# A change to a kernel

A Trainium2 kernel in Tile for eight cores. Each change is traced through the code before it is run; then its result is given, and at the end why.

## The inputs

From the reference program:

~~~python
kernel_name = 'mk_adaln_d1_jaxref_r8_2581e8'
~~~

The reference program's inputs, by name, type and shape, before any split over the cores:

~~~text
L0_attn_x: bfloat16 [16, 512, 128]
L0_attn_Wq: bfloat16 [128, 128]
L0_attn_bq: bfloat16 [128]
L0_attn_Wk: bfloat16 [128, 128]
L0_attn_bk: bfloat16 [128]
L0_attn_Wv: bfloat16 [128, 128]
L0_attn_bv: bfloat16 [128]
L0_attn_Wo: bfloat16 [128, 128]
L0_attn_bo: bfloat16 [128]
L0_attn_ln_g: bfloat16 [128]
L0_attn_ln_b: bfloat16 [128]
L0_ffn_router_w: bfloat16 [128, 8]
L0_ffn_w_in: bfloat16 [8, 128, 128]
L0_ffn_b_in: bfloat16 [8, 128]
L0_ffn_w_out: bfloat16 [8, 128, 128]
L0_ffn_b_out: bfloat16 [8, 128]
L0_c: bfloat16 [16, 128]
L0_wmod: bfloat16 [128, 768]
~~~

## The kernel

This version passes the check below.

~~~python
from concourse import mybir
from concourse.libnrt import (
    PhysicalAddress,
    get_dma_mask_from_physical,
    logical_to_physical_core_id,
)
F32 = mybir.dt.float32
BF16 = mybir.dt.bfloat16
ACT = mybir.ActivationFunctionType
ALU = mybir.AluOpType
AX = mybir.AxisListType
ENG = mybir.EngineType
N_CORES = 8
S = 2
P = 128
J = 4
JH = 2
C = 128
H = 16
D = 8
E = 8
T = J * P
EPS = 1e-5
BROW = 32
ORDER = """
loads constants:0 first_norm cmat::p yz0_0:0:_ xn0_3::p xn0_0::v xn0_1::v qb0:1:_ bn1b::v mod:2:_ bqcol::p xn0_2::v
wTa:3:_ mean1::v T0:4:_ modc::a wTac::a gas::v qb1:5:_ sbb::v xz1::p gaa::v rl1_::a hT0::v vb0:2:_ wTb:3:_ rstd1::a
yz1_0:6:_ gcol::v xn1_3::v kT0:4:_ wTbc::a xn1_2::v q0::_ gab::p xn1_0::v xn1_1::p v0::_ kmax0::v qT0:3:_ vc0::a
vb1:7:_ gcm::p qmax0::v T1:4:_ kn0:2:_ hT1::v kk0::_ nqb0::p wo2:1:_ ga::v xz0::v ek0::a q1::_ gbp::p spr0::_
wog1::a qmax1::v kT1:4:_ eqT0::a st0:2:_ v1::_ kmax1::v nqb1::p wog0::a qT1:5:_ vc1::a den0:3:_ sT0::v wo3:1:_
spr1::_ ld0::a wo3c::v kn1:7:_ rd0::a eqT1::a kk1::_ rdb0::p kd0:3:_ m0:1:_ ek1::a rk0::v bi:2:_ den1:3:_ rdm0:5:_
mst0::a bic::v kd1:7:_ st1:2:_ eqn0::v ld1::a yz1_1:4:_ gb:1:_ sT1::v rd1::a oc0:5:_ rk1::v rdb1::v gbc::a m1:7:_
bp:2:_ sq0::a rdm1:3:_ wos0_4::v bos1::p bpc::v mst1::a bos0::p eqn1::v var0:5:_ bpr0::_ xa0:2:_ wos1_6::v rl0::a
wos1_4::p xb0::_ bpr1::_ rs0::a wos1_2::v oc1:5:_ rr0:7:_ wos1_0::p wos0_2::v sq1::a xa1:3:_ eqr0::v xb1::_
wos0_6::p var1:5:_ ys0_0::_ rl1::a xc0::_ wos0_0::p rs1::a sqx0::a rr1:5:_ eqr1::v varx0:7:_ xcc0::v rlx0::a xc1::_
rsx0::a ys1_0::_ ys1_1::_ table::a xcc1::v rrx0:7:_ h2T0::v l0:7:_ hid6:2:_ sqx1::a top0::v hid1:5:_ gelu6::a
hid2:1:_ d0::v varx1:3:_ sel0::v th0::a vex1::v hid4:7:_ gelu1::a powx1::p ea0::v hid0:3:_ eb0::v hid7:2:_ gelu4::a
ec0::v hid5:5:_ sm0::v se0::v gelu0::a rsm0::v rrx1:7:_ gates0::v gelu5::a h2T1::v gT0:3:_ l1:7:_ gelu2::a gTc0::v
hid10:5:_ top1::v gd5_1::_ gr1:3:_ gd3_1::p gelu7::a hid12:1:_ d1::v gate1::v gd4_1::_ yb0_0::_ gd2_1::p th1::a
gelu12_1::a gr0:2:_ ea1::v sel1::v gd7_1::_ hid11:3:_ eb1::v gd6_1::p gelu10::a ya1_0::_ gate0::v hid3:7:_
gelu12_0::a ec1::v ya0_0::_ sm1::v se1::v gelu3::a hid14:5:_ rsm1::v gates1::v hid9:1:_ gate5::v gelu14_1::a gT1:2:_
gate3::v ya5_0::_ gelu9::a gTc1::v gr8:7:_ gate4::v ya3_0::_ gelu14_0::a gd14_1::_ gd10_1::p yb1_1::_ gate2::v
hid8:1:_ gelu11::a gd11_1::_ gate7::v ya4_0::_ gd15_1::p ya2_0::_ gate6::v gelu8::a ya7_0::_ gd13_1::_ gd12_1::p
ya6_0::_ gate8::v gr9:3:_ yk0_0::a hid13:1:_ gate9::v ya8_1::_ yd0_0::_ yk0_1::a hid15:7:_ gate14_0::v gelu13_1::a
yb1_0::_ yd0_1::_ gate10::v ya9_0::_ ya14_0::_ gelu15_0::a ya9_1::_ gate11::v ya10_1::_ gelu13_0::a ya10_0::_
gate15_0::v ya8_0::_ ya11_1::_ gate12_0::v gelu15_1::a ya11_0::_ gate13_0::v ya15_0::_ ya12_0::_ gate12_1::v
ya13_0::_ gate13_1::v ya12_1::_ gate15_1::v yk1_0::a ya13_1::_ gate14_1::v ya15_1::_ yd1_0::a ya14_1::_ yk1_1::a
yd1_1::a
"""
def input_shard_spec():
    mesh = ("core_a", "core_b", "hbm")
    return {"L0_attn_x": (mesh, None, None), "L0_c": (mesh, None)}
def kernel(tc, ins, outs):
    nc = tc.nc
    out = outs[0]
    pe, act, dve, pool_e, sp = nc.tensor, nc.scalar, nc.vector, nc.gpsimd, nc.sync
    with (
        tc.tile_pool(name="sb", bufs=1) as sb,
        tc.tile_pool(name="work", bufs=2) as wk,
        tc.tile_pool(name="hbuf", bufs=16) as hb,
        tc.psum_pool(name="ps", bufs=1) as ps,
    ):
        order = [(o.split(":") + ["", ""])[:3] for o in ORDER.split()]
        names = {o[0] for o in order}
        y_last = {}
        for o in order:
            if o[0][:2] in ("ys", "yb", "ya"):
                i, h = map(int, o[0][2:].split("_"))
                y_last[i // E if o[0][1] == "a" else i, h] = o[0]
        here = ["", ""]
        def bank(name, shape=(P, 512), dt=F32):
            return ps.tile(list(shape), dt, name=name, tag=f"bank{here[0]}")
        def evac(out_, in_, scale=None, bias=None):
            if here[1] == "a":
                if scale is None and bias is None:
                    act.copy(out=out_, in_=in_)
                elif bias is None:
                    act.activation(out=out_, in_=in_, func=ACT.Copy, scale=scale)
                else:
                    act.activation(out=out_, in_=in_, func=ACT.Identity, bias=bias, scale=1.0 if scale is None else scale)
            elif scale is None and bias is None:
                dve.tensor_copy(out=out_, in_=in_)
            elif scale is None:
                dve.tensor_scalar(out=out_, in0=in_, scalar1=bias, scalar2=None, op0=ALU.add)
            elif bias is None:
                dve.tensor_scalar(out=out_, in0=in_, scalar1=scale, scalar2=None, op0=ALU.mult)
            else:
                dve.tensor_scalar(out=out_, in0=in_, scalar1=scale, scalar2=bias, op0=ALU.mult, op1=ALU.add)
        def vec():
            return pool_e if here[1] == "p" else dve
        def flat(ap):
            return ap.rearrange("p j t -> p (j t)")
        def col(n):
            return ins[n].rearrange("(c o) -> c o", o=1)
        x_sb = sb.tile([P, S, J, C], BF16, name="x_sb")
        wnat = sb.tile([P, 4, C], BF16, name="wnat")
        colb = sb.tile([P, 16], BF16, name="colb")
        cT = sb.tile([P, S], BF16, name="cT")
        wmod = sb.tile([P, 6 * C], BF16, name="wmod")
        rw = sb.tile([P, E], BF16, name="rw")
        w_in = sb.tile([P, E, C], BF16, name="w_in")
        w_out = sb.tile([P, E, C], BF16, name="w_out")
        b_out = sb.tile([E, C], BF16, name="b_out")
        land = sb.tile([P, N_CORES, S, J, C], BF16, name="land")
        ci = sb.tile([P, 2, P], BF16, name="ci")
        cmat, ident = ci[:, 0, :], ci[:, 1, :]
        eps = sb.tile([P, 1], F32, name="eps")
        ones = sb.tile([P, S], BF16, name="ones")
        inv_c = sb.tile([P, P], BF16, name="inv_c")
        headones = sb.tile([P, H], BF16, name="headones")
        mask = sb.tile([P, H, D], BF16, name="mask")
        maskf = mask[:].rearrange("p h d -> p (h d)")
        zeros = sb.tile([P, P], BF16, name="zeros")
        ident4 = ident.unsqueeze(1).to_broadcast([P, J, P])
        zeros4 = zeros[:].unsqueeze(1).to_broadcast([P, J, P])
        nqm = [sb.tile([P, J, H], BF16, name=f"nqm{s}") for s in range(S)]
        vs = [sb.tile([P, J, C], BF16, name=f"v{s}") for s in range(S)]
        gates = [sb.tile([P, J, P], BF16, name=f"gates{s}") for s in range(S)]
        bo_s = sb.tile([P, S, C], BF16, name="bo_s")
        xn = [sb.tile([P, J, C], BF16, name=f"xn{s}") for s in range(S)]
        cm = sb.tile([P, S], F32, name="cm")
        sil = sb.tile([P, S], F32, name="sil")
        sc = sb.tile([P, 2, S], BF16, name="sc")
        modc = sb.tile([P, 6, S], F32, name="modc")
        sa_c, ca_c, ga_c, sb_c, cb_c = (modc[:, i, :] for i in range(5))
        cols = sb.tile([P, 16], F32, name="cols")
        g_c, bq_c = cols[:, 10:11], cols[:, 12:13]
        nmr = sb.tile([P, S, J], F32, name="nmr")
        wT = sb.tile([P, 4, C], BF16, name="wT")
        WK, WQ, WV, WO = (wT[:, i, :] for i in range(4))
        gag = sb.tile([P, 2, S], F32, name="gag")
        gac, gbc = gag[:, 0, :], gag[:, 1, :]
        gt = sb.tile([P, 2, S], F32, name="gt")
        gs = sb.tile([P, 2, S], F32, name="gs")
        gbp = sb.tile([P, 2, S], BF16, name="gbp")
        wog = sb.tile([P, S, C], BF16, name="wog")
        gcm = sb.tile([P, C], BF16, name="gcm")
        rhsM = sb.tile([P, S, 2, C], BF16, name="rhsM")
        bpb = sb.tile([P, S], BF16, name="bpb")
        xz = [sb.tile([P, J, C], BF16, name=f"xz{s}") for s in range(S)]
        grow = sb.tile([P, S, C], F32, name="grow")
        wo_s = sb.tile([P, S, E, C], BF16, name="wo_s")
        sbb = sb.tile([P, S], BF16, name="sbb")
        b_in_s = sb.tile([P, E, S], F32, name="b_in_s")
        eqr = [sb.tile([P, J, P], BF16, name=f"eqr{s}") for s in range(S)]
        mst = [sb.tile([P, 3, C], BF16, name=f"mst{s}") for s in range(S)]
        h2T = [sb.tile([P, J, P], BF16, name=f"h2T{s}") for s in range(S)]
        gT = [sb.tile([P, J, P], BF16, name=f"gT{s}") for s in range(S)]
        g_sb = [sb.tile([P, E, T], BF16, name=f"g_sb{s}") for s in range(S)]
        y_sb = [[sb.tile([P, JH, C], BF16, name=f"y{s}_{h}") for h in range(2)] for s in range(S)]
        dst = out.rearrange("(r s) (p h j) c -> s h p r j c", s=S, h=2, j=JH)
        ln1 = [None] * S
        mhalf = sb.tile([P, J], F32, name="mhalf")
        parts = {}
        def add(name, fn, *args):
            assert name not in parts
            parts[name] = (fn, args)
        def loads():
            x_in = ins["L0_attn_x"]
            sp.dma_start(out=x_sb[:, 0], in_=x_in[0].rearrange("(p j) c -> p j c", j=J))
            act.dma_start(out=cT[:], in_=ins["L0_c"].rearrange("s c -> c s"))
            act.dma_start(out=wmod[:], in_=ins["L0_wmod"][:, :])
            sp.dma_start(out=x_sb[:, 1], in_=x_in[1].rearrange("(p j) c -> p j c", j=J))
            sp.dma_start(out=wnat[:, 0, :], in_=ins["L0_attn_Wk"][:, :])
            sp.dma_start(out=wnat[:, 1, :], in_=ins["L0_attn_Wq"][:, :])
            sp.dma_start(out=colb[:, 12:13], in_=col("L0_attn_bq"))
            sp.dma_start(out=wnat[:, 2, :], in_=ins["L0_attn_Wv"][:, :])
            sp.dma_start(out=wnat[:, 3, :], in_=ins["L0_attn_Wo"][:, :])
            sp.dma_start(out=colb[:, 13:14], in_=col("L0_attn_bv"))
            sp.dma_start(out=colb[:, 10:11], in_=col("L0_attn_ln_g"))
            sp.dma_start(out=colb[:, 11:12], in_=col("L0_attn_ln_b"))
            sp.dma_start(out=colb[:, 14:15], in_=col("L0_attn_bo"))
            sp.dma_start(out=w_out[:], in_=ins["L0_ffn_w_out"].rearrange("e h d -> h e d"))
            sp.dma_start(out=b_out[:], in_=ins["L0_ffn_b_out"][:, :])
            sp.dma_start(out=w_in[:], in_=ins["L0_ffn_w_in"].rearrange("e d h -> d e h"))
            sp.dma_start(out=rw[:], in_=ins["L0_ffn_router_w"][:, :])
            sp.dma_start(out=colb[:, 0:8], in_=ins["L0_ffn_b_in"].rearrange("e h -> h e"))
        def constants():
            dve.memset(zeros[:], 0.0)
            dve.memset(ident, 1.0)
            dve.memset(headones[:], 1.0)
            dve.memset(eps[:], EPS)
            dve.memset(mhalf[:], -0.5)
            dve.memset(ones[:], 1.0)
            dve.memset(inv_c[:], 1.0 / C)
            for s in range(S):
                dve.memset(gates[s][:], 0.0)
                dve.memset(gates[s][:, :, BROW : BROW + 1], 1.0)
            dve.memset(bo_s[:], 0.0)
            pool_e.affine_select(out=ident, in_=ident, pattern=[[-1, P]], compare_op=ALU.is_equal,
                                 fill=0.0, base=0, channel_multiplier=1)
            pool_e.affine_select(out=headones[:], in_=headones[:], pattern=[[-D, H]], compare_op=ALU.is_ge,
                                 fill=0.0, base=0, channel_multiplier=1)
            pool_e.affine_select(out=headones[:], in_=headones[:], pattern=[[D, H]], compare_op=ALU.is_ge,
                                 fill=0.0, base=D - 1, channel_multiplier=-1)
            pool_e.tensor_copy(out=mask[:], in_=headones[:].unsqueeze(2).to_broadcast([P, H, D]))
            warm_ps = bank("warm_ps")
            for _ in range(8):
                pe.matmul(warm_ps[:], lhsT=zeros[:], rhs=zeros4, start=True, stop=True)
        def centring():
            pool_e.tensor_tensor(out=cmat, in0=ident, in1=inv_c[:], op=ALU.subtract)
        def stats1(s, j0, j1):
            if j0 == 0:
                ln1[s] = (wk.tile([P, J, 6], F32, name="st"), wk.tile([P, J, 2], F32, name="mv"),
                          wk.tile([P, J], F32, name="rstd"))
            for j in range(j0, j1):
                dve.bn_stats(out=ln1[s][0][:, j, :], in_=x_sb[:, s, j, :])
        def mean1(s):
            for j in range(J):
                dve.bn_aggr(out=ln1[s][1][:, j, :], in_=ln1[s][0][:, j, :])
        def log_var1(s):
            _, mv, rstd = ln1[s]
            act.activation(out=rstd[:], in_=mv[:, :, 1], func=ACT.Ln, bias=eps[:])
        def rstd1(s):
            _, mv, rstd = ln1[s]
            act.activation(out=rstd[:], in_=rstd[:], func=ACT.Exp, scale=-0.5)
        def shift1(s):
            _, mv, rstd = ln1[s]
            vec().scalar_tensor_tensor(out=nmr[:, s, :], in0=mv[:, :, 0], scalar=-1.0, in1=rstd[:], op0=ALU.mult, op1=ALU.mult)
        def norm1(s, j):
            _, mv, rstd = ln1[s]
            if here[1] == "a":
                act.activation(out=xn[s][:, j, :], in_=x_sb[:, s, j, :], func=ACT.Identity, bias=nmr[:, s, j : j + 1],
                               scale=rstd[:, j : j + 1])
            else:
                vec().tensor_scalar(out=xn[s][:, j, :], in0=x_sb[:, s, j, :], scalar1=mv[:, j, 0:1],
                                    scalar2=rstd[:, j : j + 1], op0=ALU.subtract, op1=ALU.mult)
        def first_norm():
            pool_e.tensor_scalar(out=cm[:], in0=cT[:], scalar1=-80.0, scalar2=None, op0=ALU.max)
            stats1(0, 0, 4)
            mean1(0)
            act.activation(out=cm[:], in_=cm[:], func=ACT.Exp, scale=-1.0)
            act.activation(out=cm[:], in_=cm[:], func=ACT.Ln, bias=1.0)
            act.activation(out=cm[:], in_=cm[:], func=ACT.Exp, scale=-1.0)
            log_var1(0)
            rstd1(0)
            stats1(1, 0, 2)
            dve.tensor_tensor(out=sc[:, 0, :], in0=cm[:], in1=cT[:], op=ALU.mult)
            dve.tensor_tensor(out=sil[:], in0=cm[:], in1=cT[:], op=ALU.mult)
            dve.tensor_tensor(out=sc[:, 1, :], in0=sil[:], in1=sc[:, 0, :], op=ALU.subtract)
        wT_ps = {}
        def turn_weights(i0, i1):
            wT_ps[i0] = bank("wT_ps", (P, i1 - i0, C), BF16)
            for i in range(i0, i1):
                pe.transpose(wT_ps[i0][:, i - i0, :], wnat[:, i, :], ident)
        def keep_weights(i0, i1):
            evac(wT[:, i0:i1, :], wT_ps[i0][:])
        def modulation():
            mod_ps = bank("mod_ps", (P, 6, S))
            for blk in range(6):
                for part in range(2):
                    pe.matmul(mod_ps[:, blk, :], lhsT=wmod[:, blk * C : (blk + 1) * C], rhs=sc[:, part, :],
                              start=part == 0, stop=part == 1 and blk % 3 != 1)
                if blk % 3 == 1:
                    pe.matmul(mod_ps[:, blk, :], lhsT=ident, rhs=ones[:], start=False, stop=True)
            v["mod"] = mod_ps
        def keep_modulation():
            evac(modc[:], v["mod"][:])
        v = {}
        gg = modc[:, 2::3, :]
        def keep_sb():
            vec().tensor_copy(out=sbb[:], in_=sb_c)
        def guard_a():
            vec().scalar_tensor_tensor(out=gt[:], in0=gg, scalar=-1.0, in1=gg, op0=ALU.mult, op1=ALU.max)
        def guard_s():
            vec().tensor_scalar(out=gs[:], in0=gg, scalar1=0.0, scalar2=2.0, op0=ALU.is_ge, op1=ALU.mult)
        def guard_b():
            vec().tensor_scalar(out=gt[:], in0=gt[:], scalar1=0.25, scalar2=None, op0=ALU.max)
        def guard_c():
            vec().scalar_tensor_tensor(out=gag[:], in0=gs[:], scalar=-1.0, in1=gt[:], op0=ALU.add, op1=ALU.mult)
        def split_gb():
            vec().tensor_copy(out=gbp[:, 0, :], in_=gbc)
            vec().tensor_tensor(out=gbp[:, 1, :], in0=gbc, in1=gbp[:, 0, :], op=ALU.subtract)
        def centred_scale():
            vec().tensor_scalar(out=gcm[:], in0=cmat, scalar1=g_c, scalar2=None, op0=ALU.mult)
        def out_proj():
            v["wo"] = bank("wo_ps", (P, C))
            pe.matmul(v["wo"][:], lhsT=WO, rhs=gcm[:], start=True, stop=True)
        def guarded_wo(s):
            evac(wog[:, s, :], v["wo"][:], scale=gac[:, s : s + 1])
        def out_proj_centred():
            v["wo3"] = wo3_ps = bank("wo3_ps", (P, S, 2, C))
            for s in range(S):
                pe.matmul(wo3_ps[:, s].rearrange("p a c -> p (a c)"), lhsT=wog[:, s, :],
                          rhs=ci[:].rearrange("p a c -> p (a c)"), start=True, stop=True)
        def keep_out_proj_centred():
            evac(rhsM[:], v["wo3"][:])
        def column(i):
            vec().tensor_copy(out=cols[:, i : i + 1], in_=colb[:, i : i + 1])
        def out_bias():
            bp_ps = bank("bp_ps", (P, 1))
            pe.matmul(bp_ps[:], lhsT=WO, rhs=colb[:, 11:12], start=True, stop=True)
            v["bp"] = bp_ps
        def keep_out_bias():
            dve.scalar_tensor_tensor(out=bpb[:], in0=colb[:, 14:15].to_broadcast([P, S]), scalar=v["bp"][:], in1=gac,
                                     op0=ALU.add, op1=ALU.mult)
        def less_mean(s):
            vec().tensor_tensor(out=xz[s][:], in0=x_sb[:, s], in1=ln1[s][1][:, :, 0:1].to_broadcast([P, J, C]),
                                op=ALU.subtract)
        def rows_gb():
            gb_ps = bank("gb_ps", (P, S, C))
            for s in range(S):
                for part in range(2):
                    pe.matmul(gb_ps[:, s, :], lhsT=gbp[:, part, s : s + 1].to_broadcast([P, P]), rhs=ident,
                              start=part == 0, stop=part == 1)
            v["gb"] = gb_ps
        def keep_gb():
            evac(grow[:], v["gb"][:])
        def scaled_b_out(s):
            vec().tensor_tensor(out=bo_s[0:E, s, :], in0=b_out[:], in1=grow[0:E, s, :], op=ALU.mult)
        def bias_row(s):
            sp.dma_start(out=bo_s[BROW : BROW + 1, s, :], in_=bpb[:, s : s + 1])
        def scaled_w_out(s, e0, e1):
            vec().tensor_tensor(out=wo_s[:, s, e0:e1], in0=w_out[:, e0:e1],
                                in1=grow[:, s : s + 1, :].to_broadcast([P, e1 - e0, C]), op=ALU.mult)
        def hidden_bias():
            v["bi"] = bi_ps = bank("bi_ps", (P, E, S))
            for e in range(E):
                pe.matmul(bi_ps[:, e, :], lhsT=w_in[:, e, :], rhs=sbb[:], start=True, stop=True)
        def keep_hidden_bias():
            dve.tensor_tensor(out=b_in_s[:], in0=v["bi"][:], in1=colb[:, 0:8].unsqueeze(2).to_broadcast([P, E, S]),
                              op=ALU.add)
        def chain(s, z):
            def part(name):
                return lambda fn: add(f"{name}{s}", fn)
            def tile(name, shape, dt):
                z[name] = wk.tile(list(shape), dt, name=name)
                return z[name]
            def psum(name, shape=(P, 512), dt=F32):
                z[name] = bank(name, shape, dt)
                return z[name]
            def spread(out_, heads):
                in_ = heads[:].unsqueeze(3).to_broadcast([P, J, H, D])
                if here[1] == "a":
                    act.copy(out=out_[:], in_=in_)
                else:
                    vec().tensor_copy(out=out_[:], in_=in_)
            def rows(t, j):
                return t[:, j].rearrange("p h d -> p (h d)")
            def var(sq):
                ps_ = psum("var_ps", (P, J))
                for j in range(J):
                    pe.matmul(ps_[:, j : j + 1], lhsT=z[sq][:, j, :], rhs=inv_c[:, 0:1], start=True, stop=True)
            def log_var():
                act.activation(out=tile("lv", [P, J], F32)[:], in_=z["var_ps"][:], func=ACT.Ln, bias=eps[:])
            def rstd():
                act.activation(out=tile("r", [P, J], BF16)[:], in_=z["lv"][:], func=ACT.Exp, scale=-0.5)
            def var_eps():
                dve.tensor_scalar(out=tile("ve", [P, J], F32)[:], in0=z["var_ps"][:], scalar1=EPS, scalar2=None, op0=ALU.add)
            def rstd_pow():
                pool_e.tensor_tensor(out=tile("r", [P, J], BF16)[:], in0=z["ve"][:], in1=mhalf[:], op=ALU.pow)
            def rstd_rows():
                ps_ = psum("r_ps", (P, J, P), BF16)
                for j in range(J):
                    pe.transpose(ps_[:, j, :], z["r"][:, j : j + 1].to_broadcast([P, P]), ident)
            @part("T")
            def _():
                ps_ = psum("t_ps", (P, J, P), BF16)
                for j in range(J):
                    pe.transpose(ps_[:, j, :], xn[s][:, j, :], ident)
            @part("hT")
            def _():
                hT = tile("hT", [P, J, P], BF16)
                evac(hT[:], z["t_ps"][:], scale=ca_c[:, s : s + 1], bias=sa_c[:, s : s + 1])
            @part("qb")
            def _():
                pe.matmul(psum("q_ps")[:], lhsT=colb[:, 12:13].to_broadcast([P, P]), rhs=ident4, start=True, stop=False)
            @part("kT")
            def _():
                pe.matmul(psum("kT_ps")[:], lhsT=WK, rhs=z["hT"][:], start=True, stop=True)
            @part("q")
            def _():
                for j in range(J):
                    pe.matmul(z["q_ps"][:, j * C : (j + 1) * C], lhsT=z["hT"][:, j, :], rhs=WQ, start=False, stop=j == J - 1)
            @part("kmax")
            def _():
                dve.tensor_reduce(out=tile("nkm", [P, 1], BF16)[:], in_=z["kT_ps"][:], axis=AX.X, op=ALU.max, negate=True)
            @part("qmax")
            def _():
                dve.tensor_reduce(out=nqm[s][:].rearrange("p j h -> p (j h)"),
                                  in_=z["q_ps"][:].rearrange("p (g d) -> p g d", d=D), axis=AX.X,
                                  op=ALU.max, negate=True)
            @part("kn")
            def _():
                pe.matmul(psum("k_ps")[:], lhsT=z["nkm"][:].to_broadcast([P, P]), rhs=ident4, start=True, stop=False)
            @part("kk")
            def _():
                for j in range(J):
                    pe.matmul(z["k_ps"][:, j * C : (j + 1) * C], lhsT=z["hT"][:, j, :], rhs=WK, start=False, stop=j == J - 1)
            @part("qT")
            def _():
                pe.matmul(psum("qT_ps")[:], lhsT=WQ, rhs=z["hT"][:], start=True, stop=False)
            @part("ek")
            def _():
                act.activation(out=tile("ek", [P, J, C], BF16)[:], in_=z["k_ps"][:], func=ACT.Exp)
            @part("vb")
            def _():
                pe.matmul(psum("v_ps")[:], lhsT=colb[:, 13:14].to_broadcast([P, P]), rhs=ident4, start=True, stop=False)
            @part("v")
            def _():
                for j in range(J):
                    pe.matmul(z["v_ps"][:, j * C : (j + 1) * C], lhsT=z["hT"][:, j, :], rhs=WV, start=False, stop=j == J - 1)
            @part("nqb")
            def _():
                spread(tile("nqb", [P, J, H, D], BF16), nqm[s])
            @part("spr")
            def _():
                for j in range(J):
                    pe.matmul(z["qT_ps"][:, j * P : (j + 1) * P], lhsT=rows(z["nqb"], j), rhs=ident, start=False, stop=j == J - 1)
            @part("vc")
            def _():
                evac(flat(vs[s][:]), z["v_ps"][:])
            @part("eqT")
            def _():
                act.activation(out=tile("eqT", [P, J, P], BF16)[:], in_=z["qT_ps"][:], func=ACT.Exp, bias=bq_c)
            @part("kd")
            def _():
                ps_ = psum("kd_ps", (P, 1))
                for j in range(J):
                    pe.matmul(ps_[:], lhsT=z["ek"][:, j, :], rhs=ones[:, 0:1], start=j == 0, stop=j == J - 1)
            @part("rk")
            def _():
                dve.reciprocal(out=tile("rk", [P, 1], F32)[:], in_=z["kd_ps"][:])
            @part("st")
            def _():
                st_ps = psum("st_ps", (P, C))
                for j in range(J):
                    pe.matmul(st_ps[:], lhsT=vs[s][:, j, :], rhs=z["ek"][:, j, :], start=j == 0, stop=j == J - 1)
            @part("sT")
            def _():
                dve.tensor_tensor(out=tile("sT", [P, C], BF16)[:], in0=z["st_ps"][:], in1=maskf, op=ALU.mult)
            @part("den")
            def _():
                den_ps = psum("den_ps", (P, J, H))
                for j in range(J):
                    pe.matmul(den_ps[:, j, :], lhsT=z["eqT"][:, j, :], rhs=headones[:], start=True, stop=True)
            def rd():
                rd_c = tile("rd_c", [P, J, H], BF16)
                if f"ri{s}" in names:
                    dve.reciprocal(out=rd_c[:], in_=z["den_ps"][:])
                else:
                    act.activation(out=rd_c[:], in_=z["ld"][:], func=ACT.Exp, scale=-1.0)
            def ld():
                act.activation(out=tile("ld", [P, J, H], F32)[:], in_=z["den_ps"][:], func=ACT.Ln)
            if f"ri{s}" in names:
                part("ri")(rd)
            else:
                part("ld")(ld)
                part("rd")(rd)
            @part("rdb")
            def _():
                spread(tile("rd", [P, J, H, D], BF16), z["rd_c"])
            @part("rdm")
            def _():
                rd_ps = psum("rd_ps", (P, J, P), BF16)
                for j in range(J):
                    pe.transpose(rd_ps[:, j, :], rows(z["rd"], j), ident)
            @part("m")
            def _():
                m_ps = psum("m_ps", (P, 3 * C))
                pe.matmul(m_ps[:, 0:C], lhsT=z["sT"][:], rhs=cmat, start=True, stop=True)
                pe.matmul(m_ps[:, C:], lhsT=z["sT"][:], rhs=rhsM[:, s].rearrange("p a c -> p (a c)"), start=True, stop=True)
            @part("eqn")
            def _():
                dve.tensor_tensor(out=tile("eqn", [P, J, P], BF16)[:], in0=z["eqT"][:], in1=z["rd_ps"][:], op=ALU.mult)
            @part("mst")
            def _():
                evac(mst[s][:].rearrange("p a c -> p (a c)"), z["m_ps"][:], scale=z["rk"][:])
            @part("oc")
            def _():
                pe.matmul(psum("oc_ps")[:], lhsT=mst[s][:, 0, :], rhs=z["eqn"][:], start=True, stop=True)
            @part("sq")
            def _():
                act.activation(out=flat(tile("sq", [P, J, P], BF16)[:]), in_=z["oc_ps"][:], func=ACT.Square)
            part("var")(lambda: var("sq"))
            if f"rs{s}" in names:
                part("rl")(log_var)
                part("rs")(rstd)
            else:
                part("ve")(var_eps)
                part("pow")(rstd_pow)
            part("rr")(rstd_rows)
            @part("eqr")
            def _():
                dve.tensor_tensor(out=eqr[s][:], in0=z["eqn"][:], in1=z["r_ps"][:], op=ALU.mult)
            @part("xa")
            def _():
                pe.matmul(psum("xc_ps")[:], lhsT=cmat, rhs=bpb[:, s : s + 1].to_broadcast([P, T]), start=True, stop=False)
            @part("xb")
            def _():
                for j in range(J):
                    pe.matmul(z["xc_ps"][:, j * P : (j + 1) * P], lhsT=xz[s][:, j, :], rhs=ident, start=False, stop=False)
            @part("xc")
            def _():
                pe.matmul(z["xc_ps"][:], lhsT=mst[s][:, 1, :], rhs=eqr[s][:], start=False, stop=True)
            @part("sqx")
            def _():
                act.activation(out=flat(tile("sq2", [P, J, P], BF16)[:]), in_=z["xc_ps"][:], func=ACT.Square)
            def evac_xc():
                evac(flat(tile("xc", [P, J, P], BF16)[:]), z["xc_ps"][:], scale=cb_c[:, s : s + 1])
            if f"xcc{s}" in names:
                part("xcc")(evac_xc)
            part("varx")(lambda: var("sq2"))
            if f"rsx{s}" in names:
                part("rlx")(log_var)
                part("rsx")(rstd)
            else:
                part("vex")(var_eps)
                part("powx")(rstd_pow)
            part("rrx")(rstd_rows)
            @part("h2T")
            def _():
                if f"xcc{s}" in names:
                    dve.tensor_tensor(out=h2T[s][:], in0=z["xc"][:], in1=z["r_ps"][:], op=ALU.mult)
                else:
                    dve.scalar_tensor_tensor(out=flat(h2T[s][:]), in0=z["xc_ps"][:], scalar=cb_c[:, s : s + 1],
                                             in1=flat(z["r_ps"][:]), op0=ALU.mult, op1=ALU.mult)
            @part("l")
            def _():
                l_ps = psum("l_ps", (P, J, E))
                pe.matmul(l_ps[:], lhsT=sbb[:, s : s + 1].to_broadcast([P, P]),
                          rhs=rw[:].unsqueeze(1).to_broadcast([P, J, E]), start=True, stop=False)
                for j in range(J):
                    pe.matmul(l_ps[:, j, :], lhsT=h2T[s][:, j, :], rhs=rw[:], start=False, stop=j == J - 1)
            @part("top")
            def _():
                top = tile("top", [P, J, 8], F32)
                for j in range(J):
                    dve.max(out=top[:, j, :], in_=z["l_ps"][:, j, :])
            @part("d")
            def _():
                dve.tensor_tensor(out=tile("d", [P, J, E], F32)[:], in0=z["l_ps"][:],
                                  in1=z["top"][:, :, 0:1].to_broadcast([P, J, E]), op=ALU.subtract)
            @part("sel")
            def _():
                dve.tensor_tensor(out=tile("sel", [P, J, E], F32)[:], in0=z["l_ps"][:],
                                  in1=z["top"][:, :, 1:2].to_broadcast([P, J, E]), op=ALU.is_ge)
            @part("th")
            def _():
                act.activation(out=tile("th", [P, J, E], F32)[:], in_=z["d"][:], func=ACT.Tanh, scale=0.5)
            @part("ea")
            def _():
                dve.tensor_scalar(out=tile("ea", [P, J, E], F32)[:], in0=z["th"][:], scalar1=-1.0, scalar2=1.0, op0=ALU.mult,
                                  op1=ALU.add)
            @part("eb")
            def _():
                dve.reciprocal(out=tile("eb", [P, J, E], F32)[:], in_=z["ea"][:])
            @part("ec")
            def _():
                dve.scalar_tensor_tensor(out=tile("ex", [P, J, E], F32)[:], in0=z["th"][:], scalar=1.0, in1=z["eb"][:],
                                         op0=ALU.add, op1=ALU.mult)
            @part("sm")
            def _():
                dve.tensor_reduce(out=tile("sm", [P, J], F32)[:], in_=z["ex"][:], axis=AX.X, op=ALU.add)
            @part("se")
            def _():
                dve.tensor_tensor(out=tile("se", [P, J, E], F32)[:], in0=z["sel"][:], in1=z["ex"][:], op=ALU.mult)
            @part("rsm")
            def _():
                dve.reciprocal(out=tile("rsm", [P, J], F32)[:], in_=z["sm"][:])
            @part("gates")
            def _():
                dve.tensor_tensor(out=gates[s][:, :, 0:E], in0=z["se"][:],
                                  in1=z["rsm"][:].unsqueeze(2).to_broadcast([P, J, E]), op=ALU.mult)
            @part("gT")
            def _():
                gT_ps = psum("gT_ps", (P, J, P), BF16)
                for j in range(J):
                    pe.transpose(gT_ps[:, j, :], gates[s][:, j, :], ident)
            @part("gTc")
            def _():
                evac(gT[s][:], z["gT_ps"][:])
            def gate_send(e):
                (pool_e if here[1] == "p" else sp).dma_start(
                    out=g_sb[s][:, e, :], in_=flat(gT[s][e : e + 1]).unsqueeze(1).to_broadcast([1, P, T]))
            for e in range(E):
                if f"gd{s * E + e}_1" in names:
                    add(f"gd{s * E + e}_1", gate_send, e)
        h_ps, hs, g_ps, hgs, halves = {}, {}, {}, {}, {}
        def y_tiles(s, h):
            return range(h * JH, (h + 1) * JH) if s == S - 1 else range(J)
        def y_of(s, h, j):
            return halves[s, h][:, j % (JH if s == S - 1 else J), :]
        def y_mm(name, s, h, lhsT, rhs):
            js = y_tiles(s, h)
            for j in js:
                pe.matmul(y_of(s, h, j), lhsT=lhsT(j), rhs=rhs, start=False, stop=name == y_last[s, h] and j == js[-1])
        def y_x(s, h):
            js = y_tiles(s, h)
            y = halves[s, h] = bank(f"y{s}{h}_ps", (P, len(js), C))
            pe.matmul(y[:], lhsT=ident, rhs=x_sb[:, s, js[0] : js[-1] + 1, :], start=True, stop=False)
        def y_start(s, h):
            y_mm(f"ys{s}_{h}", s, h, lambda j: eqr[s][:, j, :], mst[s][:, 2, :])
        def y_bias(s, h):
            y_mm(f"yb{s}_{h}", s, h, lambda j: gT[s][:, j, :], bo_s[:, s, :])
        def hidden(i):
            s, e = divmod(i, E)
            h_ps[i] = bank("h_ps", (P, J, P))
            pe.matmul(h_ps[i][:], lhsT=w_in[:, e, :], rhs=h2T[s][:], start=True, stop=True)
        def js_of(h):
            return slice(0, J) if h is None else slice(h * JH, (h + 1) * JH)
        def gelu(i, h):
            s, e = divmod(i, E)
            if i not in hs:
                hs[i] = hb.tile([P, J, P], BF16, name="h")
            act.activation(out=hs[i][:, js_of(h), :], in_=h_ps[i][:, js_of(h), :], func=ACT.Gelu_apprx_tanh,
                           bias=b_in_s[:, e, s : s + 1])
        def gate_rows(i):
            s, e = divmod(i, E)
            g_ps[i] = bank("g_ps", (P, J, P), BF16)
            for j in range(J):
                pe.transpose(g_ps[i][:, j, :], gates[s][:, j, e : e + 1].to_broadcast([P, P]), ident)
        def gate(i, h):
            s, e = divmod(i, E)
            js = js_of(h)
            if i not in hgs:
                hgs[i] = hb.tile([P, J, P], BF16, name="hg")
            g = g_ps[i][:, js, :] if i in g_ps else g_sb[s][:, e, js.start * P : js.stop * P].rearrange("p (j t) -> p j t", t=P)
            dve.tensor_tensor(out=hgs[i][:, js, :], in0=hs[i][:, js, :], in1=g, op=ALU.mult)
        def y_add(i, h):
            s, e = divmod(i, E)
            y_mm(f"ya{i}_{h}", s, h, lambda j: hgs[i][:, j, :], wo_s[:, s, e, :])
        def y_keep(s, h):
            y = halves[s, h][:] if s == S - 1 else halves[s, 0][:, h * JH : (h + 1) * JH, :]
            evac(y_sb[s][h][:], y)
        def y_send(s, h):
            (act if s == S - 1 else sp).dma_start(out=dst[s, h][:, 0], in_=y_sb[s][h][:])
        add("loads", loads)
        add("constants", constants)
        add("first_norm", first_norm)
        add("wTa", turn_weights, 0, 2)
        add("wTac", keep_weights, 0, 2)
        add("mod", modulation)
        add("modc", keep_modulation)
        add("cmat", centring)
        add("gaa", guard_a)
        add("gas", guard_s)
        add("sbb", keep_sb)
        add("gab", guard_b)
        add("ga", guard_c)
        add("gbp", split_gb)
        add("gcol", column, 10)
        add("bqcol", column, 12)
        add("bn1b", stats1, 1, 2, 4)
        add("mean1", mean1, 1)
        add("rl1_", log_var1, 1)
        add("rstd1", rstd1, 1)
        for s in range(S):
            if f"nmr{s}" in names:
                add(f"nmr{s}", shift1, s)
            for j in range(J):
                add(f"xn{s}_{j}", norm1, s, j)
        add("gb", rows_gb)
        add("gbc", keep_gb)
        add("wTb", turn_weights, 2, 4)
        add("wTbc", keep_weights, 2, 4)
        add("gcm", centred_scale)
        add("wo2", out_proj)
        add("wo3", out_proj_centred)
        add("wo3c", keep_out_proj_centred)
        add("bp", out_bias)
        add("bpc", keep_out_bias)
        add("bi", hidden_bias)
        add("bic", keep_hidden_bias)
        for s in range(S):
            add(f"wog{s}", guarded_wo, s)
            add(f"xz{s}", less_mean, s)
            add(f"bos{s}", scaled_b_out, s)
            add(f"bpr{s}", bias_row, s)
            for e in range(0, E, 2):
                add(f"wos{s}_{e}", scaled_w_out, s, e, e + 2)
            chain(s, {})
            for h in range(2 if s == S - 1 else 1):
                add(f"yz{s}_{h}", y_x, s, h)
                add(f"ys{s}_{h}", y_start, s, h)
                add(f"yb{s}_{h}", y_bias, s, h)
            for h in range(2):
                add(f"yk{s}_{h}", y_keep, s, h)
                add(f"yd{s}_{h}", y_send, s, h)
        add("table", act.preload_act_table_set, "gelu_apprx_tanh_and_others")
        for i in range(S * E):
            add(f"hid{i}", hidden, i)
            for h in (0, 1) if f"gelu{i}_1" in names else (None,):
                tag = "" if h is None else f"_{h}"
                add(f"gelu{i}{tag}", gelu, i, h)
                add(f"gate{i}{tag}", gate, i, h)
            if f"gr{i}" in names:
                add(f"gr{i}", gate_rows, i)
            for h in range(2 if i >= (S - 1) * E else 1):
                add(f"ya{i}_{h}", y_add, i, h)
        assert sorted(names) == sorted(parts)
        act.preload_act_table_set("natural_log_exp_and_others")
        with tc.manual_schedule():
            for name, here[0], here[1] in order:
                fn, args = parts[name]
                fn(*args)
        pieces = [(s, h) for s in range(S) for h in range(2)]
        with tc.collective(replica_groups=[list(range(N_CORES))], shared_outs=[land[:]], sems=len(pieces)) as cc:
            for arm in tc.SwitchCoreId([ENG.Pool, ENG.SP], n=128):
                me = arm.logical % N_CORES
                if me == 0:
                    cc.wait_entry_barrier(synchronizes=[])
                    for i, (s, h) in enumerate(pieces):
                        total = 0
                        for r in range(1, N_CORES):
                            src_phys = logical_to_physical_core_id(arm.logical + r)
                            total += bin(get_dma_mask_from_physical(src_phys, arm.pa.phys)).count("1")
                        zone = land[:, 1:, s, h * JH : (h + 1) * JH, :]
                        cc.wait_inc(cc.sems[i], total, acquire=[zone])
                        sp.dma_start(out=dst[s, h][:, 1:], in_=zone)
                else:
                    root = PhysicalAddress.from_phys(logical_to_physical_core_id(arm.logical - me))
                    mask_e = get_dma_mask_from_physical(arm.pa.phys, root.phys)
                    for i, (s, h) in enumerate(pieces):
                        cc.remote_dma(land[:, me, s, h * JH : (h + 1) * JH, :], y_sb[s][h][:],
                                      remote_sem=cc.sems[i], pid=root.pnc, routing_id=root.rid,
                                      dma_engine_mask=mask_e)
~~~

## The check

Each version is built for the chip and then run in the instruction-level simulator with its race detector on. The run must end, and the outputs must be finite and agree with the reference within bounds. A version can fail by a data race, a semaphore race, a deadlock, NaN or inf, wrong values, a read of memory that it has not written, or a refusal by the build. The simulator fills memory that was never written with NaN and refuses most reads of bytes that still belong to an earlier tile. Tile gives a tile its slot at its first write; tiles of one tag take their slots in the order in which the code first writes them, while other ready work may be reordered; a deadlock over slots is found when the kernel is built. The race detector takes semaphore waits and drains, with what follows from them, as order. Queue order serves between TensorE's matmuls and transposes, except in the row-tile case below; on another engine it does not order a compute instruction's write after an earlier compute instruction's read, whatever the distance. It also counts as data races, when nothing orders them, two engines on one PSUM bank and 32-partition quadrant, reads included; two matmuls from different row tiles of one tiling mode into one bank and quadrant; and two Pool instructions in which different Q7 cores both read or both write the same 16 partitions, the cores being counted from each operand's start partition. A wait on an engine's compute instruction covers its earlier compute instructions. Most reads of SBUF or PSUM bytes last written under another tensor's name are refused, padding included.

## Change 1, to the kernel above

~~~diff
--- before.py
+++ after.py
@@ -23,29 +23,28 @@
 EPS = 1e-5
 BROW = 32
 ORDER = """
-loads constants:0 first_norm cmat::p yz0_0:0:_ xn0_3::p xn0_0::v xn0_1::v qb0:1:_ bn1b::v mod:2:_ bqcol::p xn0_2::v
-wTa:3:_ mean1::v T0:4:_ modc::a wTac::a gas::v qb1:5:_ sbb::v xz1::p gaa::v rl1_::a hT0::v vb0:2:_ wTb:3:_ rstd1::a
-yz1_0:6:_ gcol::v xn1_3::v kT0:4:_ wTbc::a xn1_2::v q0::_ gab::p xn1_0::v xn1_1::p v0::_ kmax0::v qT0:3:_ vc0::a
-vb1:7:_ gcm::p qmax0::v T1:4:_ kn0:2:_ hT1::v kk0::_ nqb0::p wo2:1:_ ga::v xz0::v ek0::a q1::_ gbp::p spr0::_
-wog1::a qmax1::v kT1:4:_ eqT0::a st0:2:_ v1::_ kmax1::v nqb1::p wog0::a qT1:5:_ vc1::a den0:3:_ sT0::v wo3:1:_
-spr1::_ ld0::a wo3c::v kn1:7:_ rd0::a eqT1::a kk1::_ rdb0::p kd0:3:_ m0:1:_ ek1::a rk0::v bi:2:_ den1:3:_ rdm0:5:_
-mst0::a bic::v kd1:7:_ st1:2:_ eqn0::v ld1::a yz1_1:4:_ gb:1:_ sT1::v rd1::a oc0:5:_ rk1::v rdb1::v gbc::a m1:7:_
-bp:2:_ sq0::a rdm1:3:_ wos0_4::v bos1::p bpc::v mst1::a bos0::p eqn1::v var0:5:_ bpr0::_ xa0:2:_ wos1_6::v rl0::a
-wos1_4::p xb0::_ bpr1::_ rs0::a wos1_2::v oc1:5:_ rr0:7:_ wos1_0::p wos0_2::v sq1::a xa1:3:_ eqr0::v xb1::_
-wos0_6::p var1:5:_ ys0_0::_ rl1::a xc0::_ wos0_0::p rs1::a sqx0::a rr1:5:_ eqr1::v varx0:7:_ xcc0::v rlx0::a xc1::_
-rsx0::a ys1_0::_ ys1_1::_ table::a xcc1::v rrx0:7:_ h2T0::v l0:7:_ hid6:2:_ sqx1::a top0::v hid1:5:_ gelu6::a
-hid2:1:_ d0::v varx1:3:_ sel0::v th0::a vex1::v hid4:7:_ gelu1::a powx1::p ea0::v hid0:3:_ eb0::v hid7:2:_ gelu4::a
-ec0::v hid5:5:_ sm0::v se0::v gelu0::a rsm0::v rrx1:7:_ gates0::v gelu5::a h2T1::v gT0:3:_ l1:7:_ gelu2::a gTc0::v
-hid10:5:_ top1::v gd5_1::_ gr1:3:_ gd3_1::p gelu7::a hid12:1:_ d1::v gate1::v gd4_1::_ yb0_0::_ gd2_1::p th1::a
-gelu12_1::a gr0:2:_ ea1::v sel1::v gd7_1::_ hid11:3:_ eb1::v gd6_1::p gelu10::a ya1_0::_ gate0::v hid3:7:_
-gelu12_0::a ec1::v ya0_0::_ sm1::v se1::v gelu3::a hid14:5:_ rsm1::v gates1::v hid9:1:_ gate5::v gelu14_1::a gT1:2:_
-gate3::v ya5_0::_ gelu9::a gTc1::v gr8:7:_ gate4::v ya3_0::_ gelu14_0::a gd14_1::_ gd10_1::p yb1_1::_ gate2::v
-hid8:1:_ gelu11::a gd11_1::_ gate7::v ya4_0::_ gd15_1::p ya2_0::_ gate6::v gelu8::a ya7_0::_ gd13_1::_ gd12_1::p
-ya6_0::_ gate8::v gr9:3:_ yk0_0::a hid13:1:_ gate9::v ya8_1::_ yd0_0::_ yk0_1::a hid15:7:_ gate14_0::v gelu13_1::a
-yb1_0::_ yd0_1::_ gate10::v ya9_0::_ ya14_0::_ gelu15_0::a ya9_1::_ gate11::v ya10_1::_ gelu13_0::a ya10_0::_
-gate15_0::v ya8_0::_ ya11_1::_ gate12_0::v gelu15_1::a ya11_0::_ gate13_0::v ya15_0::_ ya12_0::_ gate12_1::v
-ya13_0::_ gate13_1::v ya12_1::_ gate15_1::v yk1_0::a ya13_1::_ gate14_1::v ya15_1::_ yd1_0::a ya14_1::_ yk1_1::a
-yd1_1::a
+loads constants:0 first_norm cmat::p xz0::p yz1_1:0:_ nmr0::v mod:1:_ bn1b::v xn0_3::a qb1:2:_ xn0_2::p xn0_1::v
+modc::a mean1::v qb0:3:_ gaa::v wTa:1:_ xn0_0::v rl1_::a vb0:4:_ gas::p gab::v wTac::v xz1::p wTb:5:_ rstd1::a
+T0:6:_ ga::v bqcol::v nmr1::v xn1_0::v vb1:1:_ xn1_3::a hT0::v yz1_0:7:_ xn1_2::a gbp::p xn1_1::v q0::_ wTbc::v
+gcol::p T1:6:_ sbb::v gcm::p qmax0::v kT0:5:_ hT1::a v0::_ kmax0::v qT0:3:_ nqb0::a q1::_ kT1:6:_ vc0::a qmax1::v
+spr0::_ v1::_ eqT0::a qT1:4:_ kmax1::v nqb1::p kn0:2:_ vc1::a wo2:5:_ kk0::_ wog0::v den0:6:_ spr1::_ ek0::a wog1::v
+kn1:1:_ ri0::v wo3:5:_ eqT1::a kd0:2:_ st0:3:_ rdb0::v kk1::_ wo3c::a rk0::v sT0::v den1:4:_ rdm0:6:_ ek1::a bp:3:_
+m0:5:_ eqn0::v bi:2:_ ld1::a mst0::v st1:1:_ rd1::a kd1:6:_ gb:4:_ rdb1::a sT1::v oc0:5:_ rk1::v bic::v bpc::v
+gbc::a m1:1:_ bpr1::_ rdm1:2:_ sq0::a wos0_6::v wos0_2::p xa0:4:_ bpr0::_ eqn1::v mst1::a xa1:3:_ var0:5:_ wos1_0::v
+bos1::p xb1::_ rl0::a oc1:1:_ bos0::v wos0_4::p wos1_6::v rs0::a xb0::_ sq1::a rr0:5:_ wos0_0::v wos1_4::p yz0_0:2:_
+eqr0::v var1:1:_ wos1_2::p rl1::a xc0::_ rs1::a ys0_0::_ sqx0::a rr1:1:_ eqr1::v varx0:5:_ xcc0::v rlx0::a xc1::_
+rsx0::a ys1_1::_ ys1_0::_ table::a xcc1::v rrx0:5:_ h2T0::v l0:5:_ sqx1::a hid2:4:_ top0::v hid1:1:_ gelu2::a
+hid6:6:_ d0::v varx1:3:_ sel0::v th0::a vex1::v hid5:5:_ gelu1::a ea0::v powx1::p hid3:3:_ eb0::v hid0:4:_ gelu5::a
+ec0::v hid4:1:_ sm0::v se0::v gelu0::a rsm0::v rrx1:5:_ gates0::v gelu3::a h2T1::v gT0:4:_ l1:5:_ gelu4::a gTc0::v
+hid9:3:_ top1::v gd3_1::_ gr1:4:_ gd2_1::p gelu6::a hid12:1:_ d1::v gate1::v gd7_1::_ yb0_0::_ gd4_1::p th1::a
+gelu9::a gr0:6:_ sel1::v ea1::v gd6_1::_ ya1_0::_ eb1::v gelu12::a hid10:5:_ gate0::v hid8:3:_ gd5_1::_ ec1::v
+hid14:4:_ gelu10::a se1::v sm1::v ya0_0::_ rsm1::v hid13:1:_ gelu8::a gates1::v gate3::v hid7:5:_ gT1:6:_ gate2::v
+gelu14_1::a ya3_0::_ gelu7::a gTc1::v gr8:3:_ ya2_0::_ gate4::v gd13_1::_ gd12_1::p gelu14_0::a gr11:6:_ gate6::v
+ya4_0::_ gelu13::a gd14_1::_ gate7::v gd15_1::p gr10:4:_ gate5::v ya6_0::_ ya7_0::_ gate10::v ya5_0::_ gate8::v
+gr9:4:_ yk0_0::a hid11:1:_ gate9::v ya8_0::_ yd0_0::_ yk0_1::a ya8_1::_ yb1_1::_ gelu11::a gate13::v hid15:3:_
+yd0_1::_ ya9_0::_ gate12::v yb1_0::_ gelu15_0::a ya13_0::_ ya13_1::_ gate11::v ya10_0::_ ya12_0::_ gate14_0::v
+gelu15_1::a ya12_1::_ ya11_0::_ gate15_0::v ya11_1::_ gate14_1::v ya14_0::_ ya15_0::_ gate15_1::v ya9_1::_ ya14_1::_
+yk1_0::a ya15_1::_ ya10_1::_ yd1_0::a yk1_1::a yd1_1::a
 """
 def input_shard_spec():
     mesh = ("core_a", "core_b", "hbm")
@@ -437,7 +436,8 @@
             def rd():
                 rd_c = tile("rd_c", [P, J, H], BF16)
                 if f"ri{s}" in names:
-                    dve.reciprocal(out=rd_c[:], in_=z["den_ps"][:])
+                    with nc.allow_low_precision(reason="a matmul operand"):
+                        dve.reciprocal(out=rd_c[:], in_=z["den_ps"][:])
                 else:
                     act.activation(out=rd_c[:], in_=z["ld"][:], func=ACT.Exp, scale=-1.0)
             def ld():
~~~

### Trace

1. The diff, in order.
 - Hunk 1 rewrites `ORDER`. It changes issue order, engine letters and bank numbers 0 to 7. It adds `nmr0`, `nmr1`, `ri0`, `gr10` and `gr11`. It drops `ld0`, `rd0`, `gd10_1` and `gd11_1`. `gelu12`, `gelu13` and their gates become whole instead of halved.
 - Hunk 2 wraps `dve.reciprocal(out=rd_c[:], in_=z["den_ps"][:])` in `nc.allow_low_precision`. It touches `rd_c` (BF16) and `den_ps`.

2. Does `assert sorted(names) == sorted(parts)` still hold? `ri0` in `names` makes `chain` add `ri` for sample 0, and sample 1 keeps `ld1`, `rd1`. `nmr0` and `nmr1` are added under `if f"nmr{s}" in names`. `gelu12_1` and `gelu13_1` are gone, so h is None and the parts are `gelu12`, `gate12`, `gelu13`, `gate13`, which is what the order lists. The hid numbers run 2,1,6,5,3,0,4,9,12,10,8,14,13,7,11,15, all sixteen. The ya parts for sample 1 are 8,9,13,10,12,11,14,15 in half 0 and 8,13,12,11,9,14,15,10 in half 1. Scaled weights 0,2,4,6 appear for both samples. The lists match.

3. Each expert needs one gate source. `gr` covers 0,1,8,9,10,11; `gd` covers 3,2,7,4,6,5 and 13,12,14,15. In `gate`, `g_ps[i]` is taken if present, otherwise `g_sb`. All `gd` of sample 0 follow `gTc0`, those of sample 1 follow `gTc1`, and each precedes its gate (`gd5_1` before `gate5`, `gd12_1` before `gate12`). `gr10` and `gr11` come after `gates1`. No unwritten `g_sb` row is read.

4. Banks have one slot each, so it is enough that a new tile's first write follows the old tile's last read in the order. Early and middle uses:
 - Bank 0: warm, `yz1_1` until `yk1_1`.
 - Bank 1: mod, `modc`; wTa, `wTac`; vb1, v1, `vc1`; kn1, kk1, `ek1`; st1, `sT1`; m1, `mst1`; oc1, `sq1`; var1, `rl1`; rr1, `eqr1`; hid1, `gelu1`.
 - Bank 2: qb1, q1, `qmax1`; kn0, kk0, `ek0`; kd0, `rk0`; bi, `bic`; rdm1, `eqn1`; `yz0_0` until `yk0_1`.
 - Bank 3: qb0, q0, `qmax0`; qT0, spr0, `eqT0`; st0, `sT0`; bp, `bpc`; xa1, then `xcc1`, `sqx1`; varx1, `vex1`; hid3.
 - Bank 4: vb0, `vc0`; qT1, `eqT1`; den1, `ld1`; gb, `gbc`; xa0, `sqx0`, `xcc0`; hid2.
 - Bank 5: wTb, `wTbc`; kT0, `kmax0`; wo2, `wog0`, `wog1`; wo3, `wo3c`; m0, `mst0`; oc0, `sq0`; var0, `rl0`; rr0, `eqr0`; varx0, `rlx0`; rrx0, `h2T0`; l0, then `top0`, `d0`, `sel0`; hid5.
 - Bank 6: T0, `hT0`; T1, `hT1`; kT1, `kmax1`; den0, `ri0`; rdm0, `eqn0`; kd1, `rk1`; hid6. Bank 7 holds `yz1_0` only.
 Every reuse follows the last read.

5. Late bank uses, the tightest part.
 - Bank 1: hid4, `gelu4`; hid12, `gelu12`; hid13, `gelu13`; hid11, `gelu11`.
 - Bank 3: hid3, `gelu3`; hid9, `gelu9`; hid8, `gelu8`; gr8, `gate8`; hid15, `gelu15_0`, `gelu15_1`.
 - Bank 4: hid0, `gelu0`; gT0, `gTc0`; gr1, `gate1`; hid14, `gelu14_1`, `gelu14_0`; gr10, `gate10`; gr9, `gate9`.
 - Bank 5: rrx1, `h2T1`; l1, `top1`, `d1`, `sel1`; hid10, `gelu10`; hid7, `gelu7`.
 - Bank 6: `gelu6`; gr0, `gate0`; gT1, `gTc1`; gr11, `gate11`.
 The nearest call is gr10 against hid14's second half: `gelu14_0` stands before it. No slot cycle remains, and since the written sequence is itself a valid dependency order, in-order queues cannot close a loop.

6. Is any operand read before its writer in the order? `xn0_3::a` uses `bias=nmr[:, s, j : j + 1]`; `nmr0::v` precedes it and takes `mv` and `rstd` from `first_norm`. `xn1_3` and `xn1_2` on ScalarE follow `nmr1`, which follows `mean1` and `rstd1`. T0 follows all four xn0, T1 all four xn1. `xz0::p` reads the mean after `first_norm`. `ga` follows `gas` and `gab`; `gbp`, `wog` and `bpc` follow `ga`. q0 uses WQ after `wTac`, v0 uses WV after `wTbc`, `gcm` follows `gcol` and `cmat`, `eqT0` follows `bqcol`, and `bpr`, `xa` follow `bpc`. `grow` readers follow `gbc`. Each has its producer first.

7. Do the values survive the new engine letters? ScalarE normalisation gives x·rstd − mean·rstd, equal to the vector form. The Trainium skill (ScalarE: Activation LUTs) gives ACTIVATE a scale and bias that may be per-partition pointers, which also covers `hT1::a`. `mst0::v` multiplies by `rk` through `tensor_scalar`, as `evac` writes it. `ri0` replaces exp(−ln den) by 1/den; den contains an exp near 1 from the subtracted maximum, so no zero is divided.

8. Could an accumulation be cut? `y_last` for sample 0 becomes `ya5_0`, which follows ya1,0,3,2,4,6,7; `yk0_0` comes after it. For (1,0) the last is `ya15_0`, before `yk1_0`; for (1,1) it is `ya10_1`, before `yk1_1`. Each bank's one `start=True` for y covers its whole tile, and no other group shares banks 0, 7 or 2 while those are open, so no first_mm clears another's bits (PSUM page).

9. Engine legality. Compute parts marked `p` (cmat, xz, xn0_2, gas, gbp, gcol, gcm, nqb1, wos, bos1, powx1) touch SBUF only; the PSUM page bars GpSimd from PSUM. All start at partition 0, so each core keeps its own 16 partitions. `gas` on Pool is a compare and multiply on SBUF, in and out.

10. Work tiles with two buffers: `lv` is written by rl0, rl1, rlx0. Is rlx0's overwrite ordered after rs0's read on the same engine? rlx0 waits on varx0, which waits on `sqx0`, a ScalarE instruction after rs0, so the wait covers it. `r` is written by rs0, rs1, rsx0, powx1; rr0 and rr1 precede the reuses. `ld` and `ve` are used once.

11. Tables: `rlx0` and `rsx0` precede `table`; afterwards ScalarE has only Square, Tanh, Gelu and copies, and sample 1 uses the pow path. Does the BF16 reciprocal trip a precision check? Hunk 2 wraps exactly that instruction, the only reciprocal here with a BF16 output.

12. Weighing: no step left a fault standing. The riskiest new accesses are gr10 taking bank 4, closed by `gelu14_0::a` standing ahead of `gr10:4`, and the BF16 reciprocal, closed by the `nc.allow_low_precision` line. The collective section is untouched. The forecast is a pass, with small residue on the builder's view of the wrapped reciprocal and Pool compare.

Verdict before the run: it passes the check (chance of passing: 88 in 100).

### Result

The version passed the check.

## Why change 1 passed

A near version was refused by the build:

~~~text
ValueError: Not accumulating in float32! This might be a precision bug. Fix or silence `with nc.allow_low_precision(reason=...):`
~~~

From that version to this one:

~~~diff
--- before.py
+++ after.py
@@ -437,5 +437,6 @@
                 rd_c = tile("rd_c", [P, J, H], BF16)
                 if f"ri{s}" in names:
-                    dve.reciprocal(out=rd_c[:], in_=z["den_ps"][:])
+                    with nc.allow_low_precision(reason="a matmul operand"):
+                        dve.reciprocal(out=rd_c[:], in_=z["den_ps"][:])
                 else:
                     act.activation(out=rd_c[:], in_=z["ld"][:], func=ACT.Exp, scale=-1.0)
~~~

The place most likely to break is `dve.reciprocal(out=rd_c[:], in_=z["den_ps"][:])`, whose output `rd_c` is declared `BF16`. The kernel before the change lists `ld0` and `rd0` in `ORDER` and no `ri0`, so `if f"ri{s}" in names` was false for both samples. The reciprocal was never issued, and ScalarE's `Ln` and `Exp` made `rd_c` instead. The new `ORDER` lists `ri0`, so sample 0 takes the reciprocal branch for the first time.

The near version differs only by the missing `with nc.allow_low_precision(reason="a matmul operand"):`. It was refused with "Not accumulating in float32!". The message names no instruction, but this call is the only line that differs. The rule comes from the message: the builder refuses a result it wants in float32 unless the call is silenced. The other reciprocals, `rk`, `eb` and `rsm`, write `F32`.

BF16 is harmless here because `rdb` copies `rd_c` to a BF16 tile that `rdm` feeds to the TensorE.

The reordered banks hold because each new tile is written after the last listed read of the old one: `h2T0::v` stands ahead of `l0:5`, and `gate10::v`, the read of bank 4's earlier tile, ahead of `gr9:4`.

The trace in hindsight. The forecast was right. Step 11 decided it: it names the BF16 reciprocal as the only one with such an output and closes it with the hunk 2 wrapper. Steps 4 and 5 walk the banks correctly.

One step is false in part. Step 5 says "The nearest call is gr10 against hid14's second half". `gelu14_0` reads the first half, tiles 0 and 1, and seven entries stand between it and `gr10:4`. Closer calls exist: `l0:5` directly follows `h2T0::v`, and only `ya5_0` and `gate8::v` stand between `gate10::v` and `gr9:4`. Both are closed by that order.

The residue left in step 12 on the wrapped reciprocal and the Pool compare is settled by the result for the build and the simulator; a chip run is not run.

To carry over. When a reordered schedule list switches on a branch that was never issued, check each instruction there against the builder's rules, above all a reduced-precision output of a VectorE reciprocal, and look for the line that permits it.
